# A change to a kernel

A Trainium2 kernel in raw Bass. Each change is traced through the code before it is run; then its result is given, and at the end why.

## The inputs

From the reference program:

~~~python
kernel_name = 'mk_xattn_ffn_d1_seqx_r2_2a8f8b'
~~~

The reference program's inputs, by name, type and shape:

~~~text
x: float32 [32, 256, 512]
ctx_1024: float32 [32, 256, 512]
mask_SxS2_bk0: bool [256, 256]
L0_xattn_wq: float32 [512, 512]
L0_xattn_bq: float32 [512]
L0_xattn_wk: float32 [512, 512]
L0_xattn_bk: float32 [512]
L0_xattn_wv: float32 [512, 512]
L0_xattn_bv: float32 [512]
L0_xattn_wo: float32 [512, 512]
L0_xattn_bo: float32 [512]
L0_ffn_w_gate: float32 [512, 8]
L0_ffn_c_fc: float32 [8, 512, 1536]
L0_ffn_c_proj: float32 [8, 768, 512]
~~~

## The kernel

This version passes the check below. Parts that the changes do not touch are left out, as marked.

~~~python
import concourse.bass as bass
from concourse import mybir
F32 = mybir.dt.float32
F32R = mybir.dt.float32r
I32 = mybir.dt.int32
U32 = mybir.dt.uint32
U8 = mybir.dt.uint8
ALU = mybir.AluOpType
ACT = mybir.ActivationFunctionType
X_AXIS = mybir.AxisListType.X
P = 128
BATCH, SEQ, D = 32, 256, 512
HEADS, DK = 16, 32
TILES = SEQ // P
DC = D // P
HPC = P // DK
TOKENS = BATCH * SEQ
EXPERTS, TOP_K, CAPACITY = 8, 2, 2048
# ... lines 19 to 22 left out
CHUNK = 512
CT = CHUNK // P
CHUNKS = CAPACITY // CHUNK
LN_EPS = 1e-5
MASKED = 1e9
OVER = float(1 << 20)
# ... lines 29 to 34 stand in the diff
    eng.wait_ge(sem, value)
def is_step(n, number):
    return isinstance(n, int) and n == number
def settle(eng):
    eng.nop(nofuse=True)
def attention_block(nc, x, ctx_t, mask, w_attn, b_qk, b_v, b_o, w_gate, out, xn2_rows, table):
    from contextlib import ExitStack
    x_rows = x.rearrange("(b t p) d -> b p t d", t=TILES, p=P)
    out_rows = out[0:TOKENS, :].rearrange("(b t p) d -> b p t d", t=TILES, p=P)
    xn2_out = xn2_rows[0:TOKENS, :].rearrange("(b t p) d -> b p t d", t=TILES, p=P)
    with ExitStack() as stack:
        def sb(name, shape, dt=F32):
            return stack.enter_context(nc.sbuf_tensor(name, shape, dt))
        def ps(name, shape):
            return stack.enter_context(nc.psum_tensor(name, shape, F32))
        def sem(name):
# ... lines 51 to 57 stand in the diff
        bias_v = sb("bias_v", [P, D])
        bias_o = sb("bias_o", [P, D])
        mask_u8 = sb("mask_u8", [P, TILES, SEQ], U8)
# ... lines 61 to 63 left out
        before = sb("before", [P, P])
        ones = sb("ones", [P, P])
        expert_ids = sb("expert_ids", [P, EXPERTS])
# ... lines 67 to 93 stand in the diff
        rstd = sb("rstd", [P, 2, TILES])
        logits = sb("logits", [P, TILES, EXPERTS])
# ... lines 96 to 111 left out
        scores_ps = [ps(f"scores_ps{i}", [P, TILES, SEQ]) for i in range(2)]
        probs_t_ps = [ps(f"probs_t_ps{i}", [P, TILES, SEQ]) for i in range(2)]
        attn_ps = [ps(f"attn_ps{i}", [P, 512]) for i in range(2)]
# ... lines 115 to 128 stand in the diff
        ln1_rstd = sem("ln1_rstd")
        xn_ready = sem("xn_ready")
        xt_full = sem("xt_full")
        xt_hi_done = sem("xt_hi_done")
        xt_split = sem("xt_split")
        ct_hi_done = sem("ct_hi_done")
        ct_split = sem("ct_split")
        xbo_ready = sem("xbo_ready")
# ... lines 137 to 144 stand in the diff
        exped = sem("exped")
        inverted = sem("inverted")
        normed = sem("normed")
        turned = sem("turned")
        turned_copied = sem("turned_copied")
        attended = sem("attended")
        at_hi_done = sem("at_hi_done")
        at_split = sem("at_split")
        wo_full = sem("wo_full")
        x2_ready = sem("x2_ready")
        x2_stored = sem("x2_stored")
# ... lines 156 to 160 left out
        xn2_stored = sem("xn2_stored")
        x2t_full = sem("x2t_full")
        x2t_ready = sem("x2t_ready")
        logits_full = sem("logits_full")
# ... lines 165 to 170 left out
        place_used = sem("place_used")
# ... lines 172 to 174 left out
        def steps(eng, step):
            for n in range(-2, LOOPED):
                step(n, n % 2)
            with eng.Fori(LOOPED // 2, (BATCH - 3) // 2) as j:
                step(j * 2 + 1, 1, inner=True)
# ... lines 180 to 186 stand in the diff
            @block.sync
            def _(sp):
                sp.dma_start(wg[:, :, :], w_gate).then_inc(setup_loaded, 16)
                sp.dma_start(bias_qk[:, :, :], b_qk).then_inc(setup_loaded, 16)
# ... lines 191 to 220 stand in the diff
                sp.wait_ge(xn2_stored, 16 * BATCH)
            @block.gpsimd
# ... lines 223 to 229 stand in the diff
                               channel_multiplier=0).then_inc(pool_const, 1)
                nc.gpsimd.memset(half_pow[:, :], -0.5).then_inc(pool_const, 1)
                pool.wait_ge(pool_const, 6)
                nc.gpsimd.affine_select(out=ident[:, :], in_=ident[:, :], compare_op=ALU.not_equal, fill=1.0,
                                        base=0, pattern=[[-1, P]], channel_multiplier=1).then_inc(pool_const, 1)
                nc.gpsimd.affine_select(out=before[:, :], in_=before[:, :], compare_op=ALU.is_ge, fill=1.0,
                                        base=0, pattern=[[-1, P]], channel_multiplier=1).then_inc(pool_const, 1)
# ... lines 237 to 250 left out
                def step(n, p, inner=False):
                    q = 1 - p
                    for s in range(HEADS):
                        g = n * HEADS + s
                        if (s == 0 and has(n, inner, -1)) or (s > 0 and has(n, inner, 0)):
# ... lines 256 to 258 left out
                            for t in range(TILES):
                                last = nc.gpsimd.tensor_scalar(probs[:, r, t, :], probs[:, r, t, :],
                                                               row_inv[:, r, t:t + 1], 1.0, ALU.mult, ALU.mult)
                            last.then_inc(normed, 1)
                        if 1 <= s <= DC and has(n, inner, 2):
# ... lines 264 to 275 stand in the diff
                            root(1, n, ln2_var, ln2_shift, ln2_rstd)
                        if s == 7 and has(n, inner, 0):
# ... lines 278 to 289 stand in the diff
                                pool.wait_ge(defaults_stored, 16 * (EXPERTS + 2))
                            pool.wait_ge(rec_ready, n)
                            settle(pool)
# ... lines 293 to 302 left out
                pool.wait_ge(rec_stored, 16 * TILES * TOP_K * BATCH)
            @block.scalar
            def _(act):
                def step(n, p, inner=False):
                    q = 1 - p
                    heads = has(n, inner, 0)
# ... lines 309 to 317 stand in the diff
                            need(act, wo_full, n * TILES)
                        nc.scalar.copy(at[0][:, slot, :], attn_ps[slot % 2][:, 0:SEQ]).then_inc(at_hi_done, 1)
                    for s in range(HEADS):
                        g = n * HEADS + s
                        if tail if s < LAG else heads:
# ... lines 323 to 329 stand in the diff
                            for t in range(TILES):
                                last = nc.scalar.activation(probs[:, s % 4, t, :], neg_scores[:, s % 2, t, :],
# ... lines 332 to 372 stand in the diff
            @block.vector
            def _(dve):
                nc.vector.memset(ones[:, :], 1.0).then_inc(dve_const, 1)
                nc.vector.memset(members_before[:, :], 0.0).then_inc(dve_const, 1)
                dve.wait_ge(setup_loaded, 80)
                nc.vector.tensor_copy(mask_add[:, :, :], mask_u8[:, :, :]).then_inc(dve_const, 1)
                nc.vector.tensor_scalar(bias_qk[:, 0, :], bias_qk[:, 0, :], -SCALE, None, ALU.mult).then_inc(dve_const, 1)
                dve.wait_ge(dve_const, 4)
# ... lines 381 to 396 left out
                def normalise(which, source, dst, done):
# ... lines 398 to 400 left out
                    last.then_inc(done, 1)
                def step(n, p, inner=False):
                    q = 1 - p
# ... lines 404 to 414 stand in the diff
                                                at[0][:, slot, :].bitcast(F32), ALU.subtract).then_inc(at_split, 1)
                    for s in range(HEADS):
                        g = n * HEADS + s
                        if heads:
                            dve.wait_ge(scored, g + 1)
# ... lines 420 to 427 left out
                        if (s == 0 and tail) or (s > 0 and heads):
                            r = (s - 1) % 4
# ... lines 430 to 443 stand in the diff
                            attn_lo(n * DC + (s - LAG) // HPC - 1, (s - LAG) // HPC - 1)
                        if s in (4, 5) and tail:
                            t = s - 4
# ... lines 447 to 454 stand in the diff
                            settle(dve)
                            need(dve, xn2_ready, n - 1)
                            moments_of(1, ln2_step, (n - 1) * TILES, x2, ln2_var)
                        if s == 7 and tail:
                            dve.wait_ge(ln2_rstd, n)
# ... lines 460 to 471 stand in the diff
                        if s in (11, 13) and proj:
                            t = (s - 11) // 2
# ... lines 474 to 488 stand in the diff
                            for t in range(TILES):
                                nc.vector.max(top[:, t, :], logits[:, t, :]).then_inc(route_step, 1)
                            dve.wait_ge(route_step, base + 2)
                            settle(dve)
                            for t in range(TILES):
                                nc.vector.max_index(top_at[:, t, :], top[:, t, :],
                                                    logits[:, t, :]).then_inc(route_step, 1)
# ... lines 496 to 501 left out
                            for k in range(TOP_K):
                                nc.vector.tensor_tensor(
                                    chosen[:, :, k, :],
                                    expert_ids[:, None, :].to_broadcast([P, TILES, EXPERTS]),
                                    top_id[:, :, k:k + 1].to_broadcast([P, TILES, EXPERTS]),
                                    ALU.is_equal).then_inc(route_step, 1)
# ... lines 508 to 514 stand in the diff
                                                    ALU.add).then_inc(route_step, 1)
# ... lines 516 to 518 left out
                            nc.vector.tensor_tensor(rec[:, :, :, 1].bitcast(F32), weight_exp[:, :, 0:TOP_K],
                                                    weight_inv[:, :, None].to_broadcast([P, TILES, TOP_K]),
                                                    ALU.mult).then_inc(route_step, 1)
                            nc.vector.tensor_copy(rec[:, :, :, 0], tok_ids[:, :, None].to_broadcast(
                                [P, TILES, TOP_K])).then_inc(route_step, 1)
# ... lines 524 to 533 stand in the diff
                                                    ALU.add).then_inc(place_used, 1)
                            for t in range(TILES):
                                if t:
                                    dve.wait_ge(route_step, base + 2)
                                nc.vector.tensor_tensor(members_before[:, :], members_before[:, :], member[:, t, :],
                                                        ALU.add).then_inc(route_step, 1)
                            dve.wait_ge(place_used, n)
                            nc.vector.tensor_tensor(place[:, :, :], place[:, :, :], over[:, :, :],
                                                    ALU.add).then_inc(route_step, 1)
# ... lines 543 to 548 left out
                            nc.vector.tensor_reduce(place_f[:, :, :], place_k[:, :, :, :], X_AXIS,
# ... lines 550 to 555 stand in the diff
                pe.wait_ge(pool_const, 11)
                pe.wait_ge(dve_const, 6)
                pe.wait_ge(setup_loaded, 80)
                def transposed(bank, source, t, done):
                    for c in range(DC):
                        last = nc.tensor.transpose(bank[:, c * P:(c + 1) * P], source[:, t, c * P:(c + 1) * P],
                                                   ident[:, :])
                    last.then_inc(done, 1)
                def columns(bank, i, m, matrix, rhs):
                    first = True
                    for c in range(DC):
                        for a, b in PASSES:
                            last = nc.tensor.matmul(bank[:, i * SEQ:(i + 1) * SEQ],
                                                    w_parts[a][:, matrix, c, m * P:(m + 1) * P], rhs[b][:, c, :],
# ... lines 570 to 584 stand in the diff
                    proj = has(n, inner, 1)
                    tail = has(n, inner, -1)
                    xt_rhs = [part[:, :, :] for part in xt]
                    ct_rhs = [part[:, q, :, :] for part in ct]
# ... lines 589 to 603 stand in the diff
                            need(pe, turned_copied, g - LAG - 1)
                            h = (s - LAG) % HEADS
# ... lines 606 to 611 left out
                        if tail if s <= LAG else heads:
# ... lines 613 to 618 left out
                            if h == 0:
                                pe.wait_ge(v_ready, of * TILES + TILES)
                            for u in range(TILES):
                                last = nc.tensor.matmul(attn_ps[c % 2][r:r + DK, 0:SEQ],
                                                        v[:, par, u, h * DK:(h + 1) * DK],
                                                        probs_t[:, h % 2, u, :],
                                                        start=(u == 0), stop=(u == TILES - 1))
                            last.then_inc(attended, 1)
# ... lines 627 to 703 stand in the diff
    from contextlib import ExitStack
    with ExitStack() as stack:
        def sb(name, shape, dt=F32):
            return stack.enter_context(nc.sbuf_tensor(name, shape, dt))
        def ps(name, shape):
            return stack.enter_context(nc.psum_tensor(name, shape, F32))
        def sem(name):
            return stack.enter_context(nc.semaphore(name))
# ... lines 712 to 720 left out
        xt = [sb("xe_hi", [P, 2, DC, CHUNK], F32R), sb("xe_lo", [P, 2, DC, CHUNK], F32R)]
# ... lines 722 to 741 left out
        xt_hi_done = sem("xe_hi_done")
        xt_split = sem("xe_split")
# ... lines 744 to 756 left out
        with nc.Block() as block:
# ... lines 758 to 819 left out
            def _(act):
# ... lines 821 to 839 left out
                def expert(e, final):
                    for i in range(CHUNKS):
# ... lines 842 to 854 left out
                        for t in range(CT):
# ... lines 856 to 861 left out
                            nc.scalar.activation(y[:, t, :], y_ps[t % 2][:, :], ACT.Copy,
                                                 scale=recs[:, i * CT + t, 1:2].bitcast(F32)).then_inc(y_ready, 1)
# ... lines 864 to 900 left out
            def _(pe):
# ... lines 902 to 912 left out
                def expert(e, final):
                    for i in range(CHUNKS):
                        q = e * CHUNKS + i
                        need(pe, xt_split, q * DC + DC)
                        for m in range(MC):
# ... lines 918 to 924 left out
                            for bank, half in ((a_ps[m % 2], 0), (g_ps[m % 2], GATE)):
                                first = True
                                for c in range(DC):
                                    for a, b in PASSES:
# ... lines 929 to 932 left out
                                        first = False
# ... lines 934 to 950 left out
    xn2_rows = nc.dram_tensor("xn2_rows", [TOKENS + P, D], F32, kind="Internal").ap()
# ... lines 952 to 983 left out
~~~

## The check

Each version is built for the chip and then run in the instruction-level simulator with its race detector on. The run must end, and the outputs must be finite and agree with the reference within bounds. A version can fail by a data race, a semaphore race, a deadlock, NaN or inf, wrong values, a read of memory that it has not written, or a refusal by the build. The simulator fills memory that was never written with NaN and refuses most reads of bytes that still belong to an earlier tile.

## Change 1, to the kernel above

~~~diff
--- before.py
+++ after.py
@@ -29,6 +29,9 @@
 SCALE = float(DK) ** -0.5
 LAG = 3
 PASSES = ((0, 0), (0, 1), (1, 0))
+HALVES = 2
+STACKED = 16 * len(PASSES) * HPC
+W_ORDER = (1, 0, 2, 3)
 def need(eng, sem, value):
     if isinstance(value, int) and value <= 0:
         return
@@ -51,7 +54,6 @@
             return stack.enter_context(nc.semaphore(name))
         w_hi = sb("w_hi", [P, 4, DC, D], F32R)
         w_lo = sb("w_lo", [P, 4, DC, D], F32R)
-        w_raw = sb("w_raw", [P, DC, D])
         w_parts = (w_hi, w_lo)
         wg = sb("wg", [P, DC, EXPERTS])
         bias_qk = sb("bias_qk", [P, 2, DC])
@@ -67,27 +69,30 @@
         list_base = sb("list_base", [P, TILES, EXPERTS])
         half_pow = sb("half_pow", [P, TILES])
         tok_ids = sb("tok_ids", [P, TILES])
-        zeros = sb("zeros", [P, D])
         default_rec = sb("default_rec", [P, SLOTS, 2], I32)
         xin = sb("xin", [P, 2, TILES, D])
         xn = sb("xn", [P, TILES, D])
         xt = [sb("xt_hi", [P, DC, SEQ], F32R), sb("xt_lo", [P, DC, SEQ], F32R)]
         x_bo = sb("x_bo", [P, TILES, D])
-        cin = sb("cin", [P, 2, DC, SEQ])
+        zeros = x_bo[:, 0, :]
+        cin = sb("cin", [P, DC, SEQ])
         ct = [sb("ct_hi", [P, 2, DC, SEQ], F32R), sb("ct_lo", [P, 2, DC, SEQ], F32R)]
-        qt = sb("qt", [P, 2, DC, SEQ])
-        kt = sb("kt", [P, 2, DC, SEQ])
+        qk = [sb("qk_hi", [P, 2, DC, SEQ], F32R), sb("qk_lo", [P, 2, DC, SEQ], F32R)]
+        stacks = [sb(f"{name}_stack", [len(PASSES) * DK, DC, HPC, SEQ], F32R) for name in "qk"]
         v = sb("v", [P, 2, TILES, D])
-        neg_scores = sb("neg_scores", [P, 2, TILES, SEQ])
+        scores_sb = sb("scores_sb", [P, 4, TILES, SEQ])
+        neg_scores = scores_sb[:, 0:2]
+        probs_t = scores_sb[:, 2:4]
         probs = sb("probs", [P, 4, TILES, SEQ])
-        probs_t = sb("probs_t", [P, 2, TILES, SEQ])
         low = sb("low", [P, 4, TILES])
         row_sum = sb("row_sum", [P, 4, TILES])
         row_inv = sb("row_inv", [P, 4, TILES])
         at = [sb("at_hi", [P, DC, SEQ], F32R), sb("at_lo", [P, DC, SEQ], F32R)]
-        x2 = sb("x2", [P, TILES, D])
-        xn2 = sb("xn2", [P, TILES, D])
-        x2t = sb("x2t", [P, DC, SEQ])
+        x2_xn2 = sb("x2_xn2", [P, 2, TILES, D])
+        x2, xn2 = x2_xn2[:, 0], x2_xn2[:, 1]
+        x2t = x2.rearrange("p t (c i) -> p (t c) i", i=SEQ)
+        w_raw = [a.rearrange("p a t (c i) -> p (a t c) i", i=i).rearrange("p (c j) i -> p c (j i)", j=D // i)
+                 for a, i in ((x2_xn2, D), (probs, SEQ), (v, D), (scores_sb, SEQ))]
         stats = sb("stats", [P, 2, TILES, 6])
         moments = sb("moments", [P, 2, TILES, 2])
         shifted = sb("shifted", [P, 2, TILES])
@@ -115,14 +120,14 @@
         bank_a = ps("bank_a", [P, 512])
         bank_b = ps("bank_b", [P, 512])
         setup_loaded = sem("setup_loaded")
-        w_loaded = sem("w_loaded")
+        w_loaded = [sem(f"w_loaded{i}") for i in range(4)]
         w_hi_done = sem("w_hi_done")
         w_split = sem("w_split")
         pool_const = sem("pool_const")
         dve_const = sem("dve_const")
         defaults_stored = sem("defaults_stored")
         x_loaded = [sem(f"x_loaded{i}") for i in range(2)]
-        c_loaded = [sem(f"c_loaded{i}") for i in range(2)]
+        c_loaded = sem("c_loaded")
         ln1_step = sem("ln1_step")
         ln1_var = sem("ln1_var")
         ln1_shift = sem("ln1_shift")
@@ -137,8 +142,10 @@
         q_full = sem("q_full")
         k_full = sem("k_full")
         v_full = sem("v_full")
+        qk_hi_done = [sem(f"{name}_hi_done") for name in "qk"]
         q_ready = sem("q_ready")
         k_ready = sem("k_ready")
+        stacked = [[sem(f"{name}_stacked{half}") for half in range(HALVES)] for name in "qk"]
         v_ready = sem("v_ready")
         scored = sem("scored")
         masked = sem("masked")
@@ -180,7 +187,11 @@
                 step(j * 2 + 2, 0, inner=True)
             for n in range(BATCH - 3, BATCH + 1):
                 step(n, n % 2)
+        X, Y = 0, 1
+        QK_AT = {1: (1, 0, Y), 2: (1, 1, X), 7: (0, 0, X), 9: (0, 1, Y)}
         LOOPED = 3
+        def bank_of(role, p):
+            return (bank_a, bank_b)[(role + p) % 2]
         def has(n, inner, ahead):
             return inner or 0 <= n + ahead < BATCH
         with nc.Block() as block:
@@ -191,30 +202,53 @@
                 sp.dma_start(bias_v[:, :], b_v).then_inc(setup_loaded, 16)
                 sp.dma_start(bias_o[:, :], b_o).then_inc(setup_loaded, 16)
                 sp.dma_start(mask_u8[:, :, :], mask.rearrange("(t p) k -> p t k", p=P)).then_inc(setup_loaded, 16)
-                def load(n, p):
-                    need(sp, ct_split, DC * (n - 1))
-                    sp.dma_start(cin[:, p, :, :], ctx_t[n]).then_inc(c_loaded[p], 16)
+                def load_w(i):
+                    sp.dma_start(w_raw[i], w_attn[W_ORDER[i]]).then_inc(w_loaded[i], 16)
+                def load_c(n):
+                    need(sp, ct_split, n * DC)
+                    sp.dma_start(cin[:, :, :], ctx_t[n]).then_inc(c_loaded, 16)
+                def load_x(n, p):
                     need(sp, xn_ready, n - 1)
                     need(sp, xbo_ready, n - 1)
                     sp.dma_start(xin[:, p, :, :], x_rows[n]).then_inc(x_loaded[p], 16)
+                def stack_heads(n, half):
+                    chunks = slice(half * DC // HALVES, (half + 1) * DC // HALVES)
+                    need(sp, scored, (n - 1) * HEADS + (half + 1) * HEADS // HALVES)
+                    for which, ready in ((1, k_ready), (0, q_ready)):
+                        sp.wait_ge(ready, n * DC + (half + 1) * DC // HALVES)
+                        for r in range(HPC):
+                            for i, parts in enumerate(PASSES):
+                                sp.dma_start(stacks[which][i * DK:(i + 1) * DK, chunks, r, :].bitcast(F32),
+                                             qk[parts[which]][r * DK:(r + 1) * DK, which, chunks, :].bitcast(F32)).then_inc(
+                                                 stacked[which][half], 16)
                 def step(n, p, inner=False):
-                    if has(n, inner, 2):
-                        load(n + 2, p)
                     if is_step(n, -2):
-                        for m in range(4):
-                            need(sp, w_split, m)
-                            sp.dma_start(w_raw[:, :, :], w_attn[m]).then_inc(w_loaded, 16)
+                        load_w(0)
+                        load_c(0)
+                        load_x(0, 0)
+                        for i in range(1, 4):
+                            load_w(i)
+                        load_c(1)
                         sp.wait_ge(pool_const, 8)
                         for e in range(EXPERTS):
                             sp.dma_start(table[e * CAPACITY:(e + 1) * CAPACITY, :].rearrange(
                                 "(p s) r -> p s r", p=P), default_rec[:, :, :]).then_inc(defaults_stored, 16)
-                        sp.dma_start(out[TOKENS:TOKENS + P, :], zeros[:, :]).then_inc(defaults_stored, 16)
-                        sp.dma_start(xn2_rows[TOKENS:TOKENS + P, :], zeros[:, :]).then_inc(defaults_stored, 16)
+                        sp.dma_start(out[TOKENS:TOKENS + P, :], zeros).then_inc(defaults_stored, 16)
+                        sp.dma_start(xn2_rows[TOKENS:TOKENS + P, :], zeros).then_inc(defaults_stored, 16)
+                        return
+                    if has(n, inner, 0):
+                        stack_heads(n, 1)
+                    if has(n, inner, 3):
+                        load_c(n + 3)
                     if has(n, inner, -1):
                         sp.wait_ge(x2_ready, n * TILES)
-                        sp.dma_start(out_rows[n - 1], x2[:, :, :]).then_inc(x2_stored, 16)
+                        sp.dma_start(out_rows[n - 1], x2).then_inc(x2_stored, 16)
                         sp.wait_ge(xn2_ready, n)
-                        sp.dma_start(xn2_out[n - 1], xn2[:, :, :]).then_inc(xn2_stored, 16)
+                        sp.dma_start(xn2_out[n - 1], xn2).then_inc(xn2_stored, 16)
+                    if has(n, inner, 2):
+                        load_x(n + 2, p)
+                    if has(n, inner, 1):
+                        stack_heads(n + 1, 0)
                 steps(sp, step)
                 sp.wait_ge(defaults_stored, 16 * (EXPERTS + 2))
                 sp.wait_ge(x2_stored, 16 * BATCH)
@@ -223,7 +257,7 @@
             def _(pool):
                 nc.gpsimd.memset(ident[:, :], 0.0).then_inc(pool_const, 1)
                 nc.gpsimd.memset(before[:, :], 0.0).then_inc(pool_const, 1)
-                nc.gpsimd.memset(zeros[:, :], 0.0).then_inc(pool_const, 1)
+                nc.gpsimd.memset(zeros, 0.0).then_inc(pool_const, 1)
                 nc.gpsimd.iota(default_rec[:, :, 0], pattern=[[0, SLOTS]], base=TOKENS,
                                channel_multiplier=1).then_inc(pool_const, 1)
                 nc.gpsimd.iota(default_rec[:, :, 1], pattern=[[0, SLOTS]], base=0,
@@ -264,12 +298,12 @@
                             c = s - 1
                             b = n + 2
                             if c == 0:
-                                pool.wait_ge(c_loaded[p], (n - p) * 8 + 32)
+                                pool.wait_ge(c_loaded, n * 16 + 48)
                                 need(pool, v_full, TILES * (n + 1))
                                 settle(pool)
-                            nc.gpsimd.tensor_copy(ct[0][:, p, c, :], cin[:, p, c, :]).then_inc(ct_hi_done, 1)
+                            nc.gpsimd.tensor_copy(ct[0][:, p, c, :], cin[:, c, :]).then_inc(ct_hi_done, 1)
                             pool.wait_ge(ct_hi_done, b * DC + c + 1)
-                            nc.gpsimd.tensor_tensor(ct[1][:, p, c, :], cin[:, p, c, :],
+                            nc.gpsimd.tensor_tensor(ct[1][:, p, c, :], cin[:, c, :],
                                                     ct[0][:, p, c, :].bitcast(F32),
                                                     ALU.subtract).then_inc(ct_split, 1)
                         if s == 6 and has(n, inner, -1):
@@ -278,12 +312,13 @@
                             pool.wait_ge(x_loaded[p], (n - p) * 8 + 16)
                             if is_step(n, 0):
                                 pool.wait_ge(setup_loaded, 80)
+                                pool.wait_ge(defaults_stored, 16 * (EXPERTS + 2))
                             need(pool, x2_ready, n * TILES)
                             settle(pool)
                             for t in range(TILES):
                                 last = nc.gpsimd.tensor_tensor(x_bo[:, t, :], xin[:, p, t, :], bias_o[:, :], ALU.add)
                             last.then_inc(xbo_ready, 1)
-                        if s == 10 and has(n, inner, 2):
+                        if s == 11 and has(n, inner, 2):
                             root(0, n + 3, ln1_var, ln1_shift, ln1_rstd)
                         if s == 15 and has(n, inner, -1):
                             if is_step(n, 1):
@@ -309,9 +344,10 @@
                     proj = has(n, inner, 1)
                     tail = has(n, inner, -1)
                     if is_step(n, -2):
-                        for m in range(4):
-                            act.wait_ge(w_loaded, 16 * (m + 1))
-                            nc.scalar.copy(w_hi[:, m, :, :], w_raw[:, :, :]).then_inc(w_hi_done, 1)
+                        for i, m in enumerate(W_ORDER):
+                            act.wait_ge(w_loaded[i], 16)
+                            nc.scalar.activation(w_hi[:, m, :, :], w_raw[i], ACT.Copy,
+                                                 scale=1.0 if m else -SCALE).then_inc(w_hi_done, 1)
                     def attn_hi(group, slot):
                         act.wait_ge(attended, group * HPC + HPC)
                         if slot == 0:
@@ -323,7 +359,7 @@
                             act.wait_ge(turned, g - LAG + 1)
                             need(act, attended, g - LAG - 1)
                             r = (s - LAG) % 2
-                            nc.scalar.copy(probs_t[:, r, :, :], probs_t_ps[r][:, :, :]).then_inc(turned_copied, 1)
+                            nc.scalar.copy(probs_t[:, r], probs_t_ps[r][:, :, :]).then_inc(turned_copied, 1)
                         if heads:
                             act.wait_ge(masked, g + 1)
                             need(act, turned, g - 3)
@@ -332,41 +368,36 @@
                                                             ACT.Exp, scale=-1.0, bias=low[:, s % 4, t:t + 1],
                                                             accum_out=row_sum[:, s % 4, t:t + 1])
                             last.then_inc(exped, 1)
-                        if s == 0 and proj:
-                            need(act, q_full, (n + 1) * 2)
-                            for t in range(TILES):
-                                act.wait_ge(xt_full, (n + 1) * TILES + t + 1)
-                                bank = (bank_a, bank_b)[t]
-                                nc.scalar.copy(xt[0][:, :, t * P:(t + 1) * P],
-                                               bank[:, :].rearrange("p (c i) -> p c i", c=DC)).then_inc(xt_hi_done, 1)
-                        for which, full, ready, dst, scale, at_slots in (
-                                (1, k_full, k_ready, kt, 1.0, (1, 3)), (0, q_full, q_ready, qt, -SCALE, (7, 9))):
-                            if s in at_slots and proj:
-                                half = at_slots.index(s)
-                                act.wait_ge(full, (n + 1) * 2 + half + 1)
-                                if half == 0:
-                                    need(act, scored, n * HEADS)
-                                if is_step(n, -1):
-                                    act.wait_ge(dve_const, 4)
-                                    act.wait_ge(setup_loaded, 80)
-                                bank = (bank_a, bank_b)[half]
-                                for i in range(2):
-                                    m = half * 2 + i
-                                    nc.scalar.activation(dst[:, q, m, :], bank[:, i * SEQ:(i + 1) * SEQ],
-                                                         ACT.Identity, scale=scale,
-                                                         bias=bias_qk[:, which, m:m + 1]).then_inc(ready, 1)
+                        if s in (0, 3) and proj:
+                            t = s // 3
+                            if t == 0:
+                                need(act, q_full, (n + 1) * 2)
+                            act.wait_ge(xt_full, (n + 1) * TILES + t + 1)
+                            nc.scalar.copy(xt[0][:, :, t * P:(t + 1) * P], bank_of((X, Y)[t], p)[:, :].rearrange(
+                                "p (c i) -> p c i", c=DC)).then_inc(xt_hi_done, 1)
+                        if s in QK_AT and proj:
+                            which, half, role = QK_AT[s]
+                            act.wait_ge((q_full, k_full)[which], (n + 1) * 2 + half + 1)
+                            need(act, stacked[which][half], (n + 1) * STACKED)
+                            if is_step(n, -1):
+                                act.wait_ge(dve_const, 4)
+                                act.wait_ge(setup_loaded, 80)
+                            for i in range(2):
+                                m = half * 2 + i
+                                nc.scalar.activation(qk[0][:, which, m, :],
+                                                     bank_of(role, p)[:, i * SEQ:(i + 1) * SEQ], ACT.Identity,
+                                                     bias=bias_qk[:, which, m:m + 1]).then_inc(qk_hi_done[which], 1)
                         if s == LAG and tail:
                             attn_hi(n * DC - 1, DC - 1)
                         if s > LAG and (s - LAG) % HPC == 0 and heads:
                             attn_hi(n * DC + (s - LAG) // HPC - 1, (s - LAG) // HPC - 1)
-                        if s == 10 and tail:
-                            need(act, logits_full, n - 1)
-                            for t in range(TILES):
-                                act.wait_ge(x2t_full, n * TILES - TILES + t + 1)
-                                bank = (bank_a, bank_b)[t]
-                                nc.scalar.copy(x2t[:, :, t * P:(t + 1) * P],
-                                               bank[:, :].rearrange("p (c i) -> p c i", c=DC)).then_inc(x2t_ready, 1)
-                        if s == 13 and tail:
+                        if s in (9, 11) and tail:
+                            t = (s - 9) // 2
+                            act.wait_ge(x2_stored, n * 16)
+                            act.wait_ge(x2t_full, n * TILES - TILES + t + 1)
+                            nc.scalar.copy(x2t[:, :, t * P:(t + 1) * P], bank_of(X, p)[:, :].rearrange(
+                                "p (c i) -> p c i", c=DC)).then_inc(x2t_ready, 1)
+                        if s == 14 and tail:
                             act.wait_ge(fall_ready, n)
                             nc.scalar.activation(weight_exp[:, :, :], fall[:, :, :], ACT.Exp).then_inc(weight_exped, 1)
                 steps(act, step)
@@ -404,11 +435,14 @@
                     heads = has(n, inner, 0)
                     proj = has(n, inner, 1)
                     tail = has(n, inner, -1)
+                    def split_w(i):
+                        m = W_ORDER[i]
+                        dve.wait_ge(w_hi_done, i + 1)
+                        nc.vector.scalar_tensor_tensor(w_lo[:, m, :, :], w_raw[i], 1.0 if m else -SCALE,
+                                                       w_hi[:, m, :, :].bitcast(F32), ALU.mult,
+                                                       ALU.subtract).then_inc(w_split, 1)
                     if is_step(n, -2):
-                        for m in range(4):
-                            dve.wait_ge(w_hi_done, m + 1)
-                            nc.vector.tensor_tensor(w_lo[:, m, :, :], w_raw[:, :, :], w_hi[:, m, :, :].bitcast(F32),
-                                                    ALU.subtract).then_inc(w_split, 1)
+                        split_w(0)
                     def attn_lo(group, slot):
                         dve.wait_ge(at_hi_done, group + 1)
                         nc.vector.tensor_tensor(at[1][:, slot, :], attn_ps[slot % 2][:, 0:SEQ],
@@ -430,14 +464,22 @@
                             dve.wait_ge(exped, g)
                             need(dve, normed, g - 4)
                             nc.vector.reciprocal(row_inv[:, r, :], row_sum[:, r, :]).then_inc(inverted, 1)
-                        if s == 0 and proj:
-                            for t in range(TILES):
-                                dve.wait_ge(xt_hi_done, (n + 1) * TILES + t + 1)
-                                bank = (bank_a, bank_b)[t]
-                                nc.vector.tensor_tensor(xt[1][:, :, t * P:(t + 1) * P],
-                                                        bank[:, :].rearrange("p (c i) -> p c i", c=DC),
-                                                        xt[0][:, :, t * P:(t + 1) * P].bitcast(F32),
-                                                        ALU.subtract).then_inc(xt_split, 1)
+                        if s in (0, 3) and proj:
+                            t = s // 3
+                            dve.wait_ge(xt_hi_done, (n + 1) * TILES + t + 1)
+                            nc.vector.tensor_tensor(xt[1][:, :, t * P:(t + 1) * P],
+                                                    bank_of((X, Y)[t], p)[:, :].rearrange("p (c i) -> p c i", c=DC),
+                                                    xt[0][:, :, t * P:(t + 1) * P].bitcast(F32),
+                                                    ALU.subtract).then_inc(xt_split, 1)
+                        if s in QK_AT and proj:
+                            which, half, role = QK_AT[s]
+                            for i in range(2):
+                                m = half * 2 + i
+                                dve.wait_ge(qk_hi_done[which], (n + 1) * DC + m + 1)
+                                nc.vector.scalar_tensor_tensor(
+                                    qk[1][:, which, m, :], bank_of(role, p)[:, i * SEQ:(i + 1) * SEQ],
+                                    bias_qk[:, which, m:m + 1], qk[0][:, which, m, :].bitcast(F32), ALU.add,
+                                    ALU.subtract).then_inc((q_ready, k_ready)[which], 1)
                         if s == LAG and tail:
                             attn_lo(n * DC - 1, DC - 1)
                         if s > LAG and (s - LAG) % HPC == 0 and heads:
@@ -447,8 +489,8 @@
                             dve.wait_ge(wo_full, n * TILES - TILES + t + 1)
                             if t == 0:
                                 dve.wait_ge(xbo_ready, n)
-                                need(dve, x2_stored, (n - 1) * 16)
-                            nc.vector.tensor_tensor(x2[:, t, :], (bank_a, bank_b)[t][:, :], x_bo[:, t, :],
+                                need(dve, logits_full, n - 1)
+                            nc.vector.tensor_tensor(x2[:, t, :], bank_of((X, Y)[t], p)[:, :], x_bo[:, t, :],
                                                     ALU.add).then_inc(x2_ready, 1)
                         if s == 5 and tail:
                             dve.wait_ge(x2_ready, n * TILES)
@@ -460,12 +502,12 @@
                             need(dve, xn2_stored, (n - 1) * 16)
                             need(dve, x2t_full, (n - 1) * TILES)
                             normalise(1, x2, xn2, xn2_ready)
-                        if s == 9 and has(n, inner, 2):
+                        if s == 10 and has(n, inner, 2):
                             dve.wait_ge(x_loaded[p], (n - p) * 8 + 32)
                             settle(dve)
                             need(dve, xn_ready, n + 2)
                             moments_of(0, ln1_step, (n + 2) * TILES, xin[:, p], ln1_var)
-                        if s == 11 and has(n, inner, 2):
+                        if s == 12 and has(n, inner, 2):
                             dve.wait_ge(ln1_rstd, n + 3)
                             need(dve, xt_full, (n + 2) * TILES)
                             normalise(0, xin[:, p], xn, xn_ready)
@@ -474,15 +516,15 @@
                             dve.wait_ge(v_full, (n + 1) * TILES + t + 1)
                             if t == 0:
                                 need(dve, attended, n * HEADS)
-                            nc.vector.tensor_tensor(v[:, q, t, :], bank_a[:, :], bias_v[:, :],
+                            nc.vector.tensor_tensor(v[:, q, t, :], bank_of(Y, p)[:, :], bias_v[:, :],
                                                     ALU.add).then_inc(v_ready, 1)
-                        if s == 12 and tail:
+                        if s == 13 and tail:
                             base = (n - 1) * ROUTE
                             dve.wait_ge(logits_full, n)
                             need(dve, rec_stored, (n - 1) * 16 * TILES * TOP_K)
                             need(dve, route_step, base)
                             need(dve, rec_ready, n - 1)
-                            nc.vector.tensor_copy(logits[:, :, :], bank_b[:, 0:TILES * EXPERTS].rearrange(
+                            nc.vector.tensor_copy(logits[:, :, :], bank_of(X, p)[:, 0:TILES * EXPERTS].rearrange(
                                 "p (t e) -> p t e", e=EXPERTS)).then_inc(logits_copied, 1)
                             dve.wait_ge(logits_copied, n)
                             settle(dve)
@@ -508,7 +550,7 @@
                             dve.wait_ge(route_step, base + 7)
                             nc.vector.tensor_tensor(member[:, :, :], chosen[:, :, 0, :], chosen[:, :, 1, :],
                                                     ALU.add).then_inc(member_ready, 1)
-                        if s == 13 and tail:
+                        if s == 14 and tail:
                             base = (n - 1) * ROUTE + 7
                             dve.wait_ge(weight_exped, n)
                             nc.vector.tensor_reduce(weight_sum[:, :], weight_exp[:, :, :], X_AXIS,
@@ -524,10 +566,10 @@
                             dve.wait_ge(route_step, base + 4)
                             nc.vector.tensor_scalar(tok_ids[:, :], tok_ids[:, :], float(SEQ), None,
                                                     ALU.add).then_inc(route_step, 1)
-                        if s == 14 and tail:
+                        if s == 15 and tail:
                             base = (n - 1) * ROUTE + 12
                             dve.wait_ge(place_full, n)
-                            places = bank_b[:, 0:TILES * EXPERTS].rearrange("p (t e) -> p t e", e=EXPERTS)
+                            places = bank_of(X, p)[:, 0:TILES * EXPERTS].rearrange("p (t e) -> p t e", e=EXPERTS)
                             nc.vector.tensor_scalar(over[:, :, :], places, float(CAPACITY), OVER, ALU.is_ge,
                                                     ALU.mult).then_inc(route_step, 1)
                             nc.vector.tensor_tensor(place[:, :, :], places, list_base[:, :, :],
@@ -550,6 +592,9 @@
                                                     ALU.add).then_inc(place_step, 1)
                             dve.wait_ge(place_step, n * 2)
                             nc.vector.tensor_copy(place_i[:, :, :], place_f[:, :, :]).then_inc(rec_ready, 1)
+                    if is_step(n, -2):
+                        for i in range(1, 4):
+                            split_w(i)
                 steps(dve, step)
             @block.tensor
             def _(pe):
@@ -570,15 +615,16 @@
                                                     start=first, stop=(c == DC - 1 and (a, b) == PASSES[-1]))
                             first = False
                     return last
-                def rows(bank, matrix, lhs, t, done):
-                    first = True
-                    for c in range(DC):
+                def rows(bank, matrix, lhs, t, done, chunks=range(DC)):
+                    first = chunks[0] == 0
+                    for c in chunks:
                         for a, b in PASSES:
                             last = nc.tensor.matmul(bank[:, :], lhs[a][:, c, t * P:(t + 1) * P],
                                                     w_parts[b][:, matrix, c, :],
                                                     start=first, stop=(c == DC - 1 and (a, b) == PASSES[-1]))
                             first = False
-                    last.then_inc(done, 1)
+                    if chunks[-1] == DC - 1:
+                        last.then_inc(done, 1)
                 def step(n, p, inner=False):
                     q = 1 - p
                     heads = has(n, inner, 0)
@@ -589,15 +635,14 @@
                     for s in range(HEADS):
                         g = n * HEADS + s
                         if heads:
-                            if s == 0:
-                                pe.wait_ge(q_ready, n * DC + DC)
-                                pe.wait_ge(k_ready, n * DC + DC)
+                            if s % (HEADS // HALVES) == 0:
+                                for which in range(2):
+                                    pe.wait_ge(stacked[which][s * HALVES // HEADS], (n + 1) * STACKED)
                             need(pe, masked, g - 1)
-                            c, r = s // HPC, (s % HPC) * DK
                             for t in range(TILES):
                                 last = nc.tensor.matmul(scores_ps[s % 2][:, t, :],
-                                                        qt[r:r + DK, p, c, t * P:(t + 1) * P],
-                                                        kt[r:r + DK, p, c, :], start=True, stop=True)
+                                                        stacks[0][:, s // HPC, s % HPC, t * P:(t + 1) * P],
+                                                        stacks[1][:, s // HPC, s % HPC, :], start=True, stop=True)
                             last.then_inc(scored, 1)
                         if tail if s < LAG else heads:
                             pe.wait_ge(normed, g - LAG + 1)
@@ -627,77 +672,85 @@
                         if s == 0 and proj:
                             pe.wait_ge(xn_ready, n + 2)
                             need(pe, v_ready, (n + 1) * TILES)
-                            transposed(bank_a, xn, 0, xt_full)
+                            transposed(bank_of(X, p), xn, 0, xt_full)
+                            if is_step(n, -1):
+                                pe.wait_ge(w_split, 1)
+                            pe.wait_ge(ct_split, (n + 2) * DC)
+                            need(pe, q_ready, (n + 1) * DC)
                             need(pe, place_used, n - 1)
-                            transposed(bank_b, xn, 1, xt_full)
-                        if s in (1, 2, 3) and proj:
-                            if s == 1:
+                            columns(bank_of(Y, p), 0, 0, 1, ct_rhs)
+                        if s == 1 and proj:
+                            columns(bank_of(Y, p), 1, 1, 1, ct_rhs).then_inc(k_full, 1)
+                        if s == 2 and proj:
+                            pe.wait_ge(xt_split, (n + 1) * TILES + 1)
+                            for i in range(2):
+                                last = columns(bank_of(X, p), i, 2 + i, 1, ct_rhs)
+                            last.then_inc(k_full, 1)
+                        if s == 3 and proj:
+                            pe.wait_ge(k_ready, (n + 1) * DC + 2)
+                            transposed(bank_of(Y, p), xn, 1, xt_full)
+                        if s == 4 and tail:
+                            pe.wait_ge(at_split, n * DC)
+                            if proj:
+                                pe.wait_ge(k_ready, (n + 1) * DC + DC)
+                            else:
+                                pe.wait_ge(v_ready, BATCH * TILES)
+                                need(pe, x2_ready, (n - 1) * TILES)
+                            rows(bank_of(X, p), 3, at, 0, wo_full)
+                        if s == 5 and tail:
+                            if proj:
+                                pe.wait_ge(xt_split, (n + 1) * TILES + 2)
+                            else:
+                                pe.wait_ge(place_used, n - 1)
+                            rows(bank_of(Y, p), 3, at, 1, wo_full)
+                        if s in (6, 7, 8, 9) and proj:
+                            m = s - 6
+                            if m == 0:
                                 if is_step(n, -1):
                                     pe.wait_ge(w_split, 4)
-                                pe.wait_ge(ct_split, (n + 2) * DC)
-                                pe.wait_ge(xt_split, (n + 1) * TILES + 1)
-                                columns(bank_a, 0, 0, 1, ct_rhs)
-                                columns(bank_a, 1, 1, 1, ct_rhs).then_inc(k_full, 1)
-                            if s == 2:
                                 pe.wait_ge(xt_split, (n + 1) * TILES + 2)
-                                columns(bank_b, 0, 2, 1, ct_rhs)
-                            if s == 3:
-                                columns(bank_b, 1, 3, 1, ct_rhs).then_inc(k_full, 1)
-                        if s in (4, 5) and tail:
-                            t = s - 4
-                            if t == 0:
-                                pe.wait_ge(at_split, n * DC)
-                            if proj:
-                                pe.wait_ge(k_ready, (n + 1) * DC + 2 * (t + 1))
-                            elif t == 0:
-                                pe.wait_ge(v_ready, BATCH * TILES)
-                                pe.wait_ge(x2t_ready, (n - 1) * TILES)
-                            else:
-                                pe.wait_ge(place_used, n - 1)
-                            rows((bank_a, bank_b)[t], 3, at, t, wo_full)
-                        if s in (6, 7, 8, 9) and proj:
-                            m = s - 6
                             if m % 2 == 0:
                                 if tail:
                                     pe.wait_ge(x2_ready, (n - 1) * TILES + m // 2 + 1)
-                                else:
-                                    pe.wait_ge(k_ready, (n + 1) * DC + m + 2)
-                            last = columns((bank_a, bank_b)[m // 2], m % 2, m, 0, xt_rhs)
+                                elif m == 0:
+                                    pe.wait_ge(k_ready, (n + 1) * DC + DC)
+                            last = columns(bank_of((X, Y)[m // 2], p), m % 2, m, 0, xt_rhs)
                             if m % 2:
                                 last.then_inc(q_full, 1)
-                        if s == 10 and tail:
+                        if s == 9 and tail:
                             pe.wait_ge(xn2_ready, n)
-                            for t in range(TILES):
-                                if proj:
-                                    pe.wait_ge(q_ready, (n + 1) * DC + 2 * (t + 1))
-                                else:
-                                    pe.wait_ge(x2_ready, (n - 1) * TILES + t + 1)
-                                transposed((bank_a, bank_b)[t], xn2, t, x2t_full)
-                        if s in (11, 13) and proj:
-                            t = (s - 11) // 2
-                            if t:
-                                pe.wait_ge(v_ready, (n + 1) * TILES + 1)
-                            elif tail:
-                                pe.wait_ge(x2t_ready, (n - 1) * TILES + 1)
+                            if proj:
+                                pe.wait_ge(q_ready, (n + 1) * DC + 2)
                             else:
-                                pe.wait_ge(q_ready, (n + 1) * DC + 2)
-                            rows(bank_a, 2, [part[:, q] for part in ct], t, v_full)
-                        if s == 12 and tail:
+                                pe.wait_ge(x2_ready, (n - 1) * TILES + 1)
+                            transposed(bank_of(X, p), xn2, 0, x2t_full)
+                        if s == 11 and tail:
+                            pe.wait_ge(x2t_ready, (n - 1) * TILES + 1)
+                            transposed(bank_of(X, p), xn2, 1, x2t_full)
+                        if s == 13 and tail:
                             pe.wait_ge(x2t_ready, n * TILES)
                             for t in range(TILES):
                                 for c in range(DC):
-                                    last = nc.tensor.matmul(bank_b[:, t * EXPERTS:(t + 1) * EXPERTS],
+                                    last = nc.tensor.matmul(bank_of(X, p)[:, t * EXPERTS:(t + 1) * EXPERTS],
                                                             x2t[:, c, t * P:(t + 1) * P], wg[:, c, :],
                                                             start=(c == 0), stop=(c == DC - 1))
                             last.then_inc(logits_full, 1)
-                        if s == 14 and tail:
+                        if s in (10, 11, 12, 13) and proj:
+                            t, half = divmod(s - 10, 2)
+                            if s == 10:
+                                pe.wait_ge(q_ready, (n + 1) * DC + DC)
+                            if s == 12:
+                                pe.wait_ge(v_ready, (n + 1) * TILES + 1)
+                            rows(bank_of(Y, p), 2, [part[:, q] for part in ct], t, v_full,
+                                 range(half * DC // 2, (half + 1) * DC // 2))
+                        if s == 15 and tail:
                             pe.wait_ge(member_ready, n)
                             for t in range(TILES):
                                 terms = [(before, member[:, t, :]), (ones, members_before[:, :])]
                                 terms += [(ones, member[:, u, :]) for u in range(t)]
                                 for i, (a, b) in enumerate(terms):
-                                    last = nc.tensor.matmul(bank_b[:, t * EXPERTS:(t + 1) * EXPERTS], a[:, :], b,
-                                                            start=(i == 0), stop=(i == len(terms) - 1))
+                                    last = nc.tensor.matmul(bank_of(X, p)[:, t * EXPERTS:(t + 1) * EXPERTS], a[:, :],
+                                                            b, start=(i == 0), stop=(i == len(terms) - 1))
                             last.then_inc(place_full, 1)
                 steps(pe, step)
 def expert_block(nc, c_fc, c_proj, out, xn2_rows, table):
~~~

### Trace

1. Hunks in order.
- Constants `HALVES`, `STACKED` = 16\*3\*4 = 192, `W_ORDER`.
- SBUF: `w_raw`, `zeros`, `qt`, `kt` and `x2t` lose their own storage. `cin` is halved. `qk` hi/lo and two 96-partition `stacks` are added. `x2t` aliases `x2`, `zeros` aliases `x_bo`, and `w_raw[i]` aliases `x2_xn2`, `probs`, `v`, `scores_sb`.
- Semaphores: `w_loaded` becomes four, `c_loaded` one, and `qk_hi_done` and `stacked` are new.
- `bank_of` swaps the roles X and Y each step.
- sync: new load order and `stack_heads`. Pool: single `cin`, a `defaults_stored` wait, `root` at s=11. ACT/DVE: weight scaling, q/k hi/lo split, shifted slots. PE: scores from `stacks`, projections re-slotted, `rows` split in halves.

2. Space. The large buffers in KiB: `w_hi`, `w_lo` 64; `bias_v`, `bias_o` 4; `xin` 8; `xn` 4; `xt` 8; `x_bo` 4; `cin` 4; `ct` 16; `qk` 16; `stacks` 2\*4\*4\*256\*4 B = 32; `v` 8; `scores_sb` 8; `probs` 8; `at` 8; `x2_xn2` 8. That is 200 KiB = 204800 B. `mask_u8` 512, `before` 512 and `ones` 512 give 206336. The partly hidden `mask_add` (2048) and `ident` (512) give 208896. The Trainium skill's SBUF page gives about 208 KiB usable, so about 3,900 B remain. The visible small tensors (`wg` 128, `default_rec` 128, `stats` 96, `logits` 64 and so on) are tens to 128 B each. Their full list is left out; it probably fits.

3. Do the `w_raw` views hold their bytes until both readers finish? Each is 8 KiB and reshapes to [128,4,512]. ACT reads it and increments `w_hi_done`; DVE waits `i + 1`, reads, and increments `w_split`. PE waits `w_split, 1` before k (i=0 is matrix 1) and `w_split, 4` before q in step -1. The first writes of `v`, `neg_scores`, `probs`, `probs_t` and `x2` all descend from PE work after that wait. Closed by `pe.wait_ge(w_split, 4)`.

4. Scaling. `w_hi[0]` is raw times -SCALE rounded, and `w_lo[0]` is raw\*(-SCALE) - hi. `bias_qk[:,0]` already carries -SCALE, so dropping the scale in the q evacuation leaves the same sign. The lo part is (bank + bias) - hi, one PSUM tensor and one SBUF tensor, legal on VectorE.

5. `zeros`: Pool memsets `x_bo[:,0]`, and sync stores it after `pool_const` 8. The first `x_bo` write is Pool step 0, s=7, behind `defaults_stored` 160. Closed.

6. `cin` and `c_loaded`. Pool step n wants n\*16+48: 16, 32, 48 for n=-2, -1, 0, which is batch n+2's load. `load_c(n)` waits `ct_split` n\*4, so only one load is in flight and no early increments can fill the count. In the loop n runs to 28, and n+3=31 is valid.

7. `stack_heads`. Each (which, half) gets 4\*3 DMAs of 16 = 192. For batch 0: half 0 in step -1 after k_ready and q_ready 2; half 1 in step 0 after 4. PE waits 192 on both operands at s=0 and s=8. Overwrite for n=1, half 0, needs `scored` 8; half 1 needs 16. ACT refills `qk` for batch n+1 only after `stacked` (n+1)\*192, while those increments cannot continue until q_ready or k_ready moves again. No semaphore race. The passes pair (q_hi,k_hi), (q_hi,k_lo), (q_lo,k_hi) over 96 rows, the intended sum. The DMA uses F32 on both sides, so no cast is asked of the sync queue.

8. Could sync block a cycle? Step n: `stack_heads(n,1)` needs step n-1's s=9 q and s=15 scores. `load_c` needs Pool s=4. The x2 and xn2 stores need DVE s=5 and s=7. `load_x(n+2)` needs Pool s=7. `stack_heads(n+1,0)` needs DVE s=7 and PE s=7. DVE first needs the x load at s=10, Pool roots at s=11, DVE normalises at s=12. ACT's `x2_stored` n\*16 at s=9 is already issued. No cycle.

9. Banks, step n=1 (p=1): X=b, Y=a. s=0 puts xt t0 in X after `v_ready` 4 (the last Y user of step 0). k goes to Y after `place_used` 0 and `q_ready` 8, which frees step 0's X. s=2: X after `xt_split` 5. s=3: Y after `k_ready` 10. s=4: X after `k_ready` 12. s=5: Y after `xt_split` 6. q at s=6 waits `x2_ready` 1, at s=8 waits 2. x2t goes to X after `q_ready` 10, v to Y after `q_ready` 12, logits to X after `x2t_ready` 2, place after `member_ready` 1. Each write has the last reader's wait.

10. Tail. n=31: X=b held v of batch 31, `v_ready` 64; Y had place, `place_used` 30. n=32: X=a held wo t=1, `x2_ready` 62; Y `place_used` 31. Closed.

11. `x2t` over `x2`: `normalise` finishes before `xn2_ready`, PE transposes after it, and ACT writes after `x2_stored` n\*16 and `x2t_full`. The next `x2` write needs `logits_full` n-1. All readers are ordered.

12. q/k evacuation: may ACT and DVE use one bank together? ACT issues i=0 then i=1 on `bank_of(role, p)`; DVE waits only `(n + 1) * DC + m + 1`, so its read of columns 0:256 can overlap ACT's read of 256:512. The Trainium skill's PSUM page says that two engines on one bank and quadrant collide, reads included. Nothing printed orders this pair. The bytes are disjoint and neither access writes the bank, so values stay right unless the checker models read-read collisions; that remains an open risk.

13. `rows` in halves: `start` only at chunk 0, `stop` at chunk 3, and between s=10 and s=11 PE writes only other banks, so v's partial sum in Y survives. The added slots also order: the ACT softmax for routing at s=14 follows DVE `fall_ready` at s=13, and place at s=15 follows `member_ready`.

14. Weighing: data flow, counts and banks close on every step followed. The riskiest new accesses are the `x2t` alias, closed by `act.wait_ge(x2_stored, n * 16)`, and the same-bank double read of step 12, not closed by a semaphore but free of any write. Space is tight but appears to fit. The forecast is a pass, with a bank conflict as the leading alternative.

Verdict before the run: it passes the check (chance of passing: 66 in 100).

### Result

The version failed with a data race.

~~~text
PsumBankConflict: PSUM bank conflict (core 0): DVE READ(bank_a) and the earlier Activation READ(bank_a) both use PSUM bank 6, partitions 0-31, and nothing orders them: the earlier instruction is Activation instruction #7 and engine DVE is only synchronized with Activation instructions through #6.
Prior Instruction I-1667 : ACT Activation out=[dt.float32r@qk_hi_set+1280:[[2048, 128], [1, 256]]] in=[dt.float32@bank_a_set+256:[[512, 128], [1, 256]], dt.float32@bias_qk_set+5:[[8, 128], [1, 1]], 1, 0] func=ActivationFunctionType.Identity  update:S[k_hi_done]++1
Current Instruction I-3061 : DVE TensorScalarPtr wait:S[k_hi_done]>=1 out=[dt.float32r@qk_lo_set+1024:[[2048, 128], [1, 256]]] in=[dt.float32@bank_a_set:[[512, 128], [1, 256]], dt.float32@bias_qk_set+4:[[8, 128], [1, 1]], dt.float32@qk_hi_set+1024:[[2048, 128], [1, 256]]] op0=AluOpType.add reverse0=False op1=AluOpType.subtract reverse1=False apply_transpose=False is_tensor_scalar_addr=False is_scalar_tensor_tensor=True is_tensor_tensor_scan=False negate_second_output=False  update:S[k_ready]++1
~~~

## Trying a fix

Step 12 of the trace names this fault. Activation instruction #7 reads `bank_a_set+256`, while DVE reads `bank_a_set` after `S[k_hi_done]>=1`, synchronized only through #6. The DVE wait must cover both evacuations of the bank; all four `QK_AT` entries share this line.

~~~diff
--- before.py
+++ after.py
@@ -476,5 +476,5 @@
                             for i in range(2):
                                 m = half * 2 + i
-                                dve.wait_ge(qk_hi_done[which], (n + 1) * DC + m + 1)
+                                dve.wait_ge(qk_hi_done[which], (n + 1) * DC + half * 2 + 2)
                                 nc.vector.scalar_tensor_tensor(
                                     qk[1][:, which, m, :], bank_of(role, p)[:, i * SEQ:(i + 1) * SEQ],
~~~

Both DVE reads now wait for counts 2 or 4 of the batch, after both ACT reads of that bank. ACT needs nothing from these DVE reads between its pair, so no cycle appears, and a later ACT increment is ordered after the counted ones. PE reuses the bank after `q_ready` or `k_ready`. The other bank handovers hold when recounted; left-out lines, numerics of the stacked scores or a fault hidden behind this early stop remain the risk. Chance of passing: 77 in 100.

The patched version passed the check.

The run confirms that one raised count orders both ACT reads of a bank before DVE's first; the patched version was not run on a chip. The patch cures the fault at all four `QK_AT` slots through the shared line. It gives up only the overlap of DVE's first read with ACT's second, which was the conflict itself. The repeated wait at the odd `m` is redundant. No other printed place needs the same mend.

## Why change 1 failed

The deciding rule comes from the Trainium skill's PSUM page: two engines on one bank and quadrant at once collide, reads against reads included, and disjoint columns do not help. Before the change, ACT alone read the q and k projections out of these banks.

A chip is exposed too: the page measured ScalarE-read with VectorE-read raising `PSUM_COLLISION`, with readers mostly getting wrong data. Overlap in this kernel on a chip is likely, not run.

The trace in hindsight. Step 12 found the pair, the wait and the missing order, then dismissed it: "neither access writes the bank, so values stay right unless the checker models read-read collisions". That contradicts the PSUM page the step had just cited, where colliding reads return wrong data. The page's rule should have made it the verdict. Step 14 repeats the error by excusing the pair as "free of any write" and by saying that banks close on every step followed.

Step 9 tested PE's writes against the last reader, but not two readers after one PE write. Its wait values recount correctly, as do step 6's 16, 32, 48 and step 7's 192. Step 2's sum also recounts, to 208896 B, and the build accepted the space. The patched version passed with a changed DVE count alone.

To carry over. When a second engine is added as a reader of a PSUM bank that another engine evacuates in several instructions, check that each of its accesses is ordered, before or after, against every access of the other engine to that bank and quadrant, even if both only read disjoint columns. A wait for the other engine's last read, as in the patch, is one way to do it.
